# A change to a kernel

A Trainium2 kernel in raw Bass. Each change is traced through the code before it is run; then its result is given, and at the end why.

## The inputs

From the reference program:

~~~python
kernel_name = 'mk_decoder_postln_d1_seqx_r8_2a3434'
~~~

The reference program's inputs, by name, type and shape:

~~~text
x: float32 [4, 256, 256]
ctx_2048: float32 [4, 512, 256]
mask_BxS2_bk0: bool [4, 512]
L0_attn_Wq: float32 [2048, 256]
L0_attn_Wk: float32 [2048, 256]
L0_attn_Wv: float32 [2048, 256]
L0_attn_Wg: float32 [2048, 256]
L0_attn_Wo: float32 [256, 2048]
L0_attn_Ws1: float32 [16, 256]
L0_attn_Ws2: float32 [1024, 16]
L0_attn_bs2: float32 [1024]
L0_attn_g_norm_weight: float32 [128]
L0_ffn_router_weight: float32 [256]
L0_ffn_router_bias: float32 [1]
L0_ffn_w1: float32 [256, 1024]
L0_ffn_b1: float32 [1024]
L0_ffn_w2: float32 [1024, 256]
L0_ffn_b2: float32 [256]
~~~

## The kernel

This version passes the check below. Parts that the changes do not touch are left out, as marked.

~~~python
import numpy as np
import concourse.bass as bass
from concourse import mybir
from contextlib import ExitStack
F32 = mybir.dt.float32
F32R = mybir.dt.float32r
U8 = mybir.dt.uint8
I32 = mybir.dt.int32
ALU = mybir.AluOpType
ACT = mybir.ActivationFunctionType
AX = mybir.AxisListType.X
B, T, D = 4, 256, 256
H, DK, M, R = 16, 128, 64, 16
S2 = 512
DFF = 1024
P = 128
KT = D // P
TT = T // P
PAIRS = H // 2
UNITS = PAIRS * B
MT = S2 // P
FT = DFF // P
CLAMP = 32.0
EPS = 1e-5
NEG = -1e30
C_COS, C_SIN, C_TRI, C_ID, C_ONES, C_ONECOL, C_HALF, C_END = 0, 256, 512, 640, 768, 896, 897, 905
V_GN, V_B1, V_RW, V_RB, V_B2, V_END = 0, 1, 9, 265, 266, 522
W_QK, W_S, W_END = 1024, KT * 1024, KT * 1024 + 128
def decoder_layer(nc, x_tok, x_feat, w_pairs, wo_pairs, ws1, consts, vectors, ctx_feat, ctx_tok,
                  mask, w1, w2, out):
    ctx = ExitStack()
    with ctx:
        def sb(name, shape, dt=F32):
            return ctx.enter_context(nc.sbuf_tensor(name, shape, dt))
        def sem(name):
            return ctx.enter_context(nc.semaphore(name))
        con = sb("con", [P, C_END])
        vec = sb("vec", [P, V_END])
# ... lines 39 to 43 left out
        acc = sb("acc", [P, B * TT, D])
        xh = sb("xh", [P, KT, B * T], F32R)
        xl = sb("xl", [P, KT, B * T], F32R)
# ... lines 47 to 52 left out
        woh = sb("woh", [P, 2, D], F32R)
        wol = sb("wol", [P, 2, D], F32R)
# ... lines 55 to 85 left out
        ogh = sb("ogh", [P, 4, P], F32R)
        ogl = sb("ogl", [P, 4, P], F32R)
# ... lines 88 to 95 left out
        w1h, w1l = wh, wl
        w2s = sb("w2s", [P, FT, D])
        halfrb = sb("halfrb", [P, 1])
        bn1, bn2, bn3 = (sb(n, [P, TT, 6]) for n in ("bn1", "bn2", "bn3"))
        st1, st2, st3 = (sb(n, [P, 5, TT]) for n in ("st1", "st2", "st3"))
        mean1, var1, root1 = (sb(n, [P, B, TT]) for n in ("mean1", "var1", "root1"))
        mean2, var2, root2 = (sb(n, [P, B, TT]) for n in ("mean2", "var2", "root2"))
        mean3, var3, root3 = (sb(n, [P, B, TT]) for n in ("mean3", "var3", "root3"))
# ... lines 104 to 108 left out
        pinv = sb("pinv", [P, B, TT])
        pval = sb("pval", [P, B, TT])
        probT = sb("probT", [P, TT, MT, P])
        x2h = woh[:, :, :].rearrange("p k (a t) -> p k a t", a=TT)
        x2l = wol[:, :, :].rearrange("p k (a t) -> p k a t", a=TT)
        rprod = sb("rprod", [P, TT, D])
        rz, rt, rw = (sb(n, [P, B, TT]) for n in ("rz", "rt", "rw"))
        hT = w1raw[:, :, :].rearrange("p k (f t) -> p (k f) t", t=T)
        yb = sb("yb", [P, TT, D])
        res = sb("res", [P, B, TT, D])
        ps = ctx.enter_context(nc.psum_tensor("ps", [P, 8, 512], F32))
        ps_q, ps_k, ps_c = ps[:, 0, :], ps[:, 1, :], ps[:, 1, 0:256]
        ps_vg, ps_o, ps_wo = ps[:, 2:4, :], ps[:, 2, :], ps[:, 3, :]
# ... lines 122 to 132 left out
        pe_q, pe_k, pe_s, pe_vg, pe_est, pe_c, pe_a, pe_p, pe_qet, pe_w2, pe_o, pe_ogt, pe_wo = (
            sem("pe_" + n) for n in ("q", "k", "s", "vg", "est", "c", "a", "p", "qet", "w2", "o", "ogt", "wo"))
# ... lines 135 to 138 left out
        ve_sum, ve_gate, ve_enz, ve_wt, ve_acc = (sem("ve_" + n) for n in ("sum", "gate", "enz", "wt", "acc"))
# ... lines 140 to 142 left out
        stored = sem("stored")
# ... lines 144 to 147 left out
        t_sc, t_max, t_nmax, t_prob = (sem("t_" + n) for n in ("sc", "max", "nmax", "prob"))
        t_pT, t_pTs = sem("t_pT"), (sem("t_pTs0"), sem("t_pTs1"))
        t_pinv, t_pval, t_r, t_x2p, t_bn2, t_st2, t_mean2, t_var2, t_root2, t_x2 = (
            sem("t_" + n) for n in ("pinv", "pval", "r", "x2p", "bn2", "st2", "mean2", "var2", "root2", "x2"))
        t_x2T, t_x2h, t_x2l, t_rprod, t_rz, t_rt, t_rw = (sem("t_" + n) for n in ("x2T", "x2h", "x2l", "rprod", "rz", "rt", "rw"))
        t_h, t_gelu = sem("t_h"), sem("t_gelu")
        t_y, t_yb, t_x3, t_bn3, t_st3, t_mean3, t_var3, t_root3, t_out = (
            sem("t_" + n) for n in ("y", "yb", "x3", "bn3", "st3", "mean3", "var3", "root3", "out"))
# ... lines 156 to 161 left out
        def after(eng, semaphore, count):
            if not isinstance(count, int) or count > 0:
                eng.wait_ge(semaphore, count)
        def over_main(eng, step):
            step(0, 0, 0)
            with eng.Fori(0, PAIRS - 1) as i:
                for b in range(1, B):
                    step(4 * i + b, i, b)
                step(4 * i + 4, i + 1, 0)
            for b in range(1, B):
                step(4 * (PAIRS - 1) + b, PAIRS - 1, b)
        SCORE_BANK, H_BANK, Y_BANK = (1, 0), (7, 6, 2), (5, 5, 1, 5)
        def is_last(u):
            return isinstance(u, int) and u == UNITS - 1
        def is_first(u):
            return isinstance(u, int) and u == 0
        def has_next_pair(p):
            return not (isinstance(p, int) and p == PAIRS - 1)
        with nc.Block() as block:
            @block.sync
            def _(sp):
# ... lines 183 to 197 left out
                sp.dma_start(ctxt[:, :, :, :], ctx_tok).then_inc(ld_tail, 16)
                sp.dma_start(w1raw[:, :, :], w1).then_inc(ld_tail, 16)
                sp.dma_start(w2s[:, :, :], w2).then_inc(ld_tail, 16)
                with sp.Fori(1, PAIRS) as i:
                    sp.wait_ge(w_qk, i)
                    sp.wait_ge(w_vg, i)
                    sp.wait_ge(w_s, i)
                    sp.dma_start(wraw[:, :], w_pairs[bass.ds(i, 1)].rearrange("a p c -> (a p) c")).then_inc(ld_w, 16)
                    sp.wait_ge(w_wo, i)
                    sp.dma_start(woraw[:, :, :], wo_pairs[bass.ds(i, 1)].rearrange("a p h d -> (a p) h d")).then_inc(ld_wo, 16)
                for b in range(B):
                    sp.wait_ge(t_out, b + 1)
                    sp.dma_start(out[:, b, :, :], res[:, b, :, :]).then_inc(stored, 16)
                sp.wait_ge(stored, 16 * B)
            @block.tensor
            def _(pe):
                def passes(o, pairs, first=True, last=True):
                    ops = [x for (ah, al, bh, bl) in pairs for x in ((ah, bh), (ah, bl), (al, bh))]
                    for n, (a, b) in enumerate(ops):
                        mm = pe.matmul(o, a, b, start=first and n == 0, stop=last and n == len(ops) - 1)
                    return mm
# ... lines 219 to 322 left out
                def project_out(u, p, b):
# ... lines 324 to 335 left out
                            pe.wait_ge(ve_gate, u + 3)
                    else:
                        pe.wait_ge(ve_acc, u)
                    for tt in range(TT):
                        mm = passes(ps_wo[:, tt * D:(tt + 1) * D], [(ogh[:, 2 * tt + h, :], ogl[:, 2 * tt + h, :], woh[:, h, :], wol[:, h, :]) for h in range(2)])
                    mm.then_inc(pe_wo, 1)
                def slot_inner(c):
                    bank, t = S1_CHUNKS[c]
                    passes(ps[:, bank, 0:t.stop - t.start], [(ws1h[:, k, :], ws1l[:, k, :], xh[:, k, t], xl[:, k, t]) for k in range(KT)]).then_inc(s1_mm, 1)
                pe.wait_ge(x_ok, 1)
                project_qk(0, 0, 0)
# ... lines 347 to 361 left out
                def turn_x1(b):
                    pe.wait_ge(t_x1, b + 1)
                    if b == 0:
                        pe.wait_ge(ve_qcos, UNITS)
                    else:
                        pe.wait_ge(t_prob, TT * b)
                    for tt in range(TT):
                        for k in range(KT):
                            mm = pe.transpose(ps[:, 0, (tt * KT + k) * P:(tt * KT + k + 1) * P], acc[:, b * TT + tt, k * P:(k + 1) * P], ident)
                    mm.then_inc(t_x1T, 1)
                def memory_scores(b, tt):
                    pe.wait_ge(t_x1Ts, b + 1)
                    if b == 0 and tt == 0:
                        pe.wait_ge(ve_enz, UNITS)
                        pe.wait_ge(mask_ok, 1)
                    if b > 0:
                        pe.wait_ge(t_prob, TT * b)
                    o = ps[:, SCORE_BANK[tt], :]
                    pe.matmul(o, one_r[:, :], mneg[:, b, :], start=True, stop=False)
                    for k in range(KT):
                        mm = pe.matmul(o, x1T[:, tt, k, :], ctxf[:, b, k, :], start=False, stop=(k == KT - 1))
                    mm.then_inc(t_sc, 1)
                def turn_memory(b):
                    pe.wait_ge(t_prob, TT * b + TT)
                    if b == 0:
                        pe.wait_ge(ve_acc, UNITS - 1)
                        pe.wait_ge(ve_wt, 2 * UNITS)
                    elif b == 1:
                        pe.wait_ge(ve_acc, UNITS)
                    for tt in range(TT):
                        for m in range(MT):
                            mm = pe.transpose(ps[:, 3 + tt, m * P:(m + 1) * P], prob[:, tt, m * P:(m + 1) * P], ident)
                    mm.then_inc(t_pT, 1)
                def readout(b):
                    for tt in range(TT):
                        pe.wait_ge(t_pTs[tt], b + 1)
                        if tt == 0 and b in (1, 2):
                            pe.wait_ge(t_yb, b)
                        for m in range(MT):
                            mm = pe.matmul(ps[:, 5, tt * D:(tt + 1) * D], probT[:, tt, m, :], ctxt[:, b, m, :], start=(m == 0), stop=(m == MT - 1))
                    mm.then_inc(t_r, 1)
                def turn_x2(b):
                    pe.wait_ge(t_x2, b + 1)
                    for k in range(KT):
                        for tt in range(TT):
                            mm = pe.transpose(ps[:, 6, (k * TT + tt) * P:(k * TT + tt + 1) * P], acc[:, b * TT + tt, k * P:(k + 1) * P], ident)
                    mm.then_inc(t_x2T, 1)
                def hidden(b):
                    pe.wait_ge(t_x2l, b + 1)
                    if b == 0:
                        pe.wait_ge(w1_ok, 2)
                        pe.wait_ge(ve_og, UNITS)
                        pe.wait_ge(ve_ogl, UNITS)
                    for f in range(FT):
                        after(pe, t_gelu, FT * b + f - 2 if f > 2 else FT * b)
                        c = slice(f * P, (f + 1) * P)
                        passes(ps[:, H_BANK[f % 3], 0:T], [(w1h[:, k, c], w1l[:, k, c], x2h[:, k, :, :].rearrange("p a t -> p (a t)"),
                               x2l[:, k, :, :].rearrange("p a t -> p (a t)")) for k in range(KT)]).then_inc(t_h, 1)
                def down(b):
                    pe.wait_ge(t_gelu, FT * b + FT)
                    if Y_BANK[b] == 5:
                        pe.wait_ge(t_x2p, b + 1)
                    else:
                        pe.wait_ge(t_prob, TT * B)
                    for tt in range(TT):
                        for f in range(FT):
                            mm = pe.matmul(ps[:, Y_BANK[b], tt * D:(tt + 1) * D], hT[:, f, tt * P:(tt + 1) * P], w2s[:, f, :], start=(f == 0), stop=(f == FT - 1))
                    mm.then_inc(t_y, 1)
                def step(u, p, b):
                    nb = (b + 1) % B
                    np_ = p + 1 if b == B - 1 and has_next_pair(p) else p
# ... lines 433 to 460 left out
                turn_outputs(UNITS - 1)
                memory_scores(1, 0)
                memory_scores(1, 1)
                project_out(UNITS - 1, PAIRS - 1, B - 1)
                turn_x2(0)
                for b in range(2):
                    hidden(b)
                    down(b)
                    turn_memory(b + 1)
                    turn_x1(b + 2)
                    readout(b + 1)
                    memory_scores(b + 2, 0)
                    turn_x2(b + 1)
                    memory_scores(b + 2, 1)
                hidden(2)
                turn_memory(3)
                readout(3)
                down(2)
                turn_x2(3)
                hidden(3)
                down(3)
            @block.scalar
            def _(act):
                def copy(o, i):
                    return act.activation(o, i, ACT.Copy)
                def swap(n, src, dst, done, ready, used):
                    act.wait_ge(ready, n + 1)
                    after(act, used, n)
                    copy(dst[0:64, :], src[64:128, :])
                    copy(dst[64:128, :], src[0:64, :]).then_inc(done, 1)
                def exp_slots(n):
                    act.wait_ge(ve_sc, n + 1)
# ... lines 493 to 556 left out
                act.wait_ge(s1_full, 3)
                copy(s1[:, T:B * T], s1_raw[:, T:B * T]).then_inc(s1_cp, 1)
                def exp_memory(b, tt):
                    act.wait_ge(t_nmax, TT * b + tt + 1)
                    after(act, t_pT, b)
                    act.activation(prob[:, tt, :], ps[:, SCORE_BANK[tt], :], ACT.Exp, bias=nmax[:, b, tt:tt + 1],
                                   scale=float(D) ** -0.5, accum_out=psums[:, b, tt:tt + 1]).then_inc(t_prob, 1)
                def memory_turned(b):
                    act.wait_ge(t_pT, b + 1)
                    after(act, t_r, b)
                    copy(probT[:, 0, :, :], ps[:, 3, :].rearrange("p (m t) -> p m t", m=MT)).then_inc(t_pTs[0], 1)
                def x2_turned(b):
                    act.wait_ge(t_x2T, b + 1)
                    after(act, t_h, FT * b)
                    copy(x2h, ps[:, 6, :].rearrange("p (k a t) -> p k a t", k=KT, a=TT)).then_inc(t_x2h, 1)
                def gelu(b):
                    act.wait_ge(t_rz, b + 1)
                    act.activation(rt[:, b, :], rz[:, b, :], ACT.Tanh, bias=halfrb[:, 0:1], scale=0.5).then_inc(t_rt, 1)
                    for f in range(FT):
                        act.wait_ge(t_h, FT * b + f + 1)
                        if f == 0:
                            after(act, t_y, b)
                        act.activation(hT[:, f, :], ps[:, H_BANK[f % 3], 0:T], ACT.Gelu_apprx_tanh,
                                       bias=vec[:, V_B1 + f:V_B1 + f + 1]).then_inc(t_gelu, 1)
                def step(u, p, b):
                    nb = (b + 1) % B
# ... lines 583 to 617 left out
                    if b == 2 and not has_next_pair(p):
# ... lines 619 to 621 left out
                        act.wait_ge(pe_vg, UNITS)
                        copy(w1h[:, :, 512:1024], w1raw[:, :, 512:1024]).then_inc(w1_hi, 1)
                over_main(act, step)
                square(UNITS - 1)
                memory_turned(0)
                outputs_turned(UNITS - 1)
                exp_memory(1, 0)
                exp_memory(1, 1)
                x2_turned(0)
                gelu(0)
                memory_turned(1)
                x2_turned(1)
                gelu(1)
                exp_memory(2, 0)
                exp_memory(2, 1)
                memory_turned(2)
                x2_turned(2)
                exp_memory(3, 0)
                exp_memory(3, 1)
                gelu(2)
                memory_turned(3)
                x2_turned(3)
                gelu(3)
            @block.vector
            def _(ve):
                tri2 = tri.unsqueeze(1).broadcast_to([P, 2, P])
# ... lines 648 to 692 left out
                def gated(u, b):
                    ve.wait_ge(po_rstd, u + 1)
                    ve.wait_ge(ve_gate, u + 1)
                    after(ve, pe_ogt, u)
                    for g in range(4):
                        mm = ve.scalar_tensor_tensor(
                            out=og[:, g, :], in0=ps_o[:, g * P:(g + 1) * P], scalar=rstd[:, g:g + 1],
                            in1=gate[:, b % 2, g // 2, (g % 2) * DK:(g % 2 + 1) * DK], op0=ALU.mult, op1=ALU.mult)
                    mm.then_inc(ve_og, 1)
                def low_outputs(u):
                    ve.wait_ge(ac_ogh, u + 1)
                    after(ve, pe_wo, u)
                    ve.tensor_tensor(ogl[:, :, :], ps_ogt.rearrange("p (a d) -> p a d", a=4), ogh[:, :, :].bitcast(F32), ALU.subtract).then_inc(ve_ogl, 1)
                def accumulate(u, b):
                    ve.wait_ge(pe_wo, u + 1)
                    after(ve, ve_acc, u)
                    a = acc[:, b * TT:(b + 1) * TT, :]
                    ve.tensor_tensor(a, ps_wo.rearrange("p (a d) -> p a d", a=TT), a, ALU.add).then_inc(ve_acc, 1)
                def low_qk(p):
                    ve.wait_ge(w_hi, p + 1)
                    ve.tensor_tensor(wl[:, :, 0:512], raw_tiles[:, :, 0:512],
                                     wh[:, :, 0:512].bitcast(F32), ALU.subtract).then_inc(w_qk, 1)
                def low_ws2(p):
                    ve.wait_ge(ws_hi, p + 1)
                    ve.tensor_tensor(ws2[64:128, :], wraw[64:128, W_S:W_END], ws2[64:128, :].bitcast(F32), ALU.subtract).then_inc(w_s, 1)
                def low_wo(p):
                    ve.wait_ge(wo_hi, p + 1)
                    ve.scalar_tensor_tensor(out=wol[:, :, :], in0=woraw[:, :, :], scalar=gn[:, 0:1], in1=woh[:, :, :].bitcast(F32),
                                            op0=ALU.mult, op1=ALU.subtract).then_inc(w_wo, 1)
# ... lines 722 to 754 left out
                ve.tensor_scalar(halfrb[:, :], vec[:, V_RB:V_RB + 1], 0.5, None, ALU.mult)
                ve.tensor_scalar(gn[:, :], vec[:, V_GN:V_GN + 1], 0.5, None, ALU.mult).then_inc(gn_ok, 1)
                ve.wait_ge(ld_xt, 16)
                ve.wait_ge(gn_ok, 1)
                def moments(b, eps, bn, st, mean, var, s_bn, s_st, s_mean, s_var):
                    for tt in range(TT):
                        ins = ve.bn_stats(bn[:, tt, :], acc[:, b * TT + tt, :])
                    ins.then_inc(s_bn, 1)
                    ve.wait_ge(s_bn, b + 1)
                    ve.tensor_tensor(st[:, 0, :], bn[:, :, 1], bn[:, :, 4], ALU.add)
                    ve.tensor_tensor(st[:, 1, :], bn[:, :, 1], bn[:, :, 4], ALU.subtract)
                    ve.tensor_tensor(st[:, 2, :], bn[:, :, 2], bn[:, :, 5], ALU.add).then_inc(s_st, 1)
                    ve.wait_ge(s_st, b + 1)
                    ve.tensor_scalar(mean[:, b, :], st[:, 0, :], 0.5, None, ALU.mult)
                    ve.scalar_tensor_tensor(out=st[:, 3, :], in0=st[:, 1, :], scalar=0.25, in1=st[:, 1, :], op0=ALU.mult, op1=ALU.mult)
                    ve.tensor_scalar(st[:, 4, :], st[:, 2, :], 1.0 / D, eps, ALU.mult, ALU.add).then_inc(s_mean, 1)
                    ve.wait_ge(s_mean, b + 1)
                    ve.tensor_tensor(var[:, b, :], st[:, 3, :], st[:, 4, :], ALU.add).then_inc(s_var, 1)
                def normalise(b, dst, mean, root, s_root, s_out):
                    ve.wait_ge(s_root, b + 1)
                    for tt in range(TT):
                        ins = ve.tensor_scalar(dst(tt), acc[:, b * TT + tt, :], mean[:, b, tt:tt + 1], root[:, b, tt:tt + 1], ALU.subtract, ALU.mult)
                    ins.then_inc(s_out, 1)
                def in_place(b):
                    return lambda tt: acc[:, b * TT + tt, :]
                def moments_x1(b):
                    ve.wait_ge(ve_acc, UNITS - B + b + 1)
                    moments(b, EPS, bn1, st1, mean1, var1, t_bn1, t_st1, t_mean1, t_var1)
                def norm_x1(b):
                    normalise(b, in_place(b), mean1, root1, t_root1, t_x1)
                def x1_turned(b):
                    ve.wait_ge(t_x1T, b + 1)
                    after(ve, t_sc, TT * b)
                    ve.tensor_copy(x1T[:, :, :, :], ps[:, 0, :].rearrange("p (a k t) -> p a k t", a=TT, k=KT)).then_inc(t_x1Ts, 1)
                def max_memory(b, tt):
                    ve.wait_ge(t_sc, TT * b + tt + 1)
                    ve.tensor_reduce(smax[:, b, tt:tt + 1], ps[:, SCORE_BANK[tt], :], AX, ALU.max).then_inc(t_max, 1)
                    ve.wait_ge(t_max, TT * b + tt + 1)
                    ve.tensor_scalar(nmax[:, b, tt:tt + 1], smax[:, b, tt:tt + 1], -float(D) ** -0.5, None, ALU.mult).then_inc(t_nmax, 1)
                def memory_turned(b):
                    ve.wait_ge(t_pT, b + 1)
                    after(ve, t_r, b)
                    ve.tensor_copy(probT[:, 1, :, :], ps[:, 4, :].rearrange("p (m t) -> p m t", m=MT)).then_inc(t_pTs[1], 1)
                    ve.wait_ge(t_prob, TT * b + TT)
                    ve.reciprocal(pinv[:, b, :], psums[:, b, :]).then_inc(t_pinv, 1)
                    ve.wait_ge(t_pinv, b + 1)
                    ve.tensor_scalar(pval[:, b, :], pinv[:, b, :], valid[:, b:b + 1], None, ALU.mult).then_inc(t_pval, 1)
                def add_memory(b):
                    ve.wait_ge(t_r, b + 1)
                    ve.wait_ge(t_pval, b + 1)
                    for tt in range(TT):
                        ins = ve.scalar_tensor_tensor(out=acc[:, b * TT + tt, :], in0=ps[:, 5, tt * D:(tt + 1) * D], scalar=pval[:, b, tt:tt + 1],
                                                      in1=acc[:, b * TT + tt, :], op0=ALU.mult, op1=ALU.add)
                    ins.then_inc(t_x2p, 1)
                    ve.wait_ge(t_x2p, b + 1)
                    moments(b, EPS, bn2, st2, mean2, var2, t_bn2, t_st2, t_mean2, t_var2)
                def norm_x2(b):
                    normalise(b, in_place(b), mean2, root2, t_root2, t_x2)
                def router(b):
                    ve.wait_ge(t_x2, b + 1)
                    ve.tensor_tensor(rprod[:, :, :], acc[:, b * TT:(b + 1) * TT, :], vec[:, V_RW:V_RW + D].unsqueeze(1).broadcast_to([P, TT, D]), ALU.mult).then_inc(t_rprod, 1)
                    ve.wait_ge(t_rprod, b + 1)
                    ve.tensor_reduce(rz[:, b, :], rprod[:, :, :], AX, ALU.add).then_inc(t_rz, 1)
                def low_x2(b):
                    ve.wait_ge(t_x2h, b + 1)
                    after(ve, t_h, FT * b)
                    ve.tensor_tensor(x2l, ps[:, 6, :].rearrange("p (k a t) -> p k a t", k=KT, a=TT), x2h.bitcast(F32),
                                     ALU.subtract).then_inc(t_x2l, 1)
                def add_ffn(b):
                    ve.wait_ge(t_rt, b + 1)
                    ve.tensor_scalar(rw[:, b, :], rt[:, b, :], 0.25, 0.25, ALU.mult, ALU.add).then_inc(t_rw, 1)
                    ve.wait_ge(t_y, b + 1)
                    b2 = vec[:, V_B2:V_B2 + D].unsqueeze(1).broadcast_to([P, TT, D])
                    ve.tensor_tensor(yb[:, :, :], ps[:, Y_BANK[b], :].rearrange("p (a d) -> p a d", a=TT), b2, ALU.add).then_inc(t_yb, 1)
                    ve.wait_ge(t_yb, b + 1)
                    ve.wait_ge(t_rw, b + 1)
                    for tt in range(TT):
                        ins = ve.scalar_tensor_tensor(out=acc[:, b * TT + tt, :], in0=yb[:, tt, :], scalar=rw[:, b, tt:tt + 1], in1=acc[:, b * TT + tt, :],
                                                      op0=ALU.mult, op1=ALU.add)
                    ins.then_inc(t_x3, 1)
                    ve.wait_ge(t_x3, b + 1)
                    moments(b, EPS / 4, bn3, st3, mean3, var3, t_bn3, t_st3, t_mean3, t_var3)
                def norm_out(b):
                    normalise(b, lambda tt: res[:, b, tt, :], mean3, root3, t_root3, t_out)
                def step(u, p, b):
                    nb = (b + 1) % B
                    if not is_first(u):
# ... lines 842 to 886 left out
                        low_wo(p)
                over_main(ve, step)
                mean_square(UNITS - 1)
                moments_x1(2)
                gated(UNITS - 1, B - 1)
                memory_turned(0)
                x1_turned(1)
                add_memory(0)
                low_outputs(UNITS - 1)
                max_memory(1, 0)
                norm_x2(0)
                max_memory(1, 1)
                low_x2(0)
                router(0)
                accumulate(UNITS - 1, B - 1)
                moments_x1(3)
                norm_x1(2)
                norm_x1(3)
                for b in range(2):
                    add_ffn(b)
                    memory_turned(b + 1)
                    x1_turned(b + 2)
                    norm_out(b)
                    add_memory(b + 1)
                    max_memory(b + 2, 0)
                    norm_x2(b + 1)
                    low_x2(b + 1)
                    max_memory(b + 2, 1)
                    router(b + 1)
                memory_turned(3)
                add_memory(3)
                norm_x2(3)
                low_x2(3)
                router(3)
                add_ffn(2)
                norm_out(2)
                add_ffn(3)
                norm_out(3)
            @block.gpsimd
            def _(po):
                sin2 = sin.unsqueeze(1).broadcast_to([P, 2, T])
                def rotate(n):
                    po.wait_ge(ac_swk, n + 1)
                    after(po, po_kr, n)
                    po.tensor_tensor(ksin[:, :].rearrange("p (h t) -> p h t", h=2), swk[:, :].rearrange("p (h t) -> p h t", h=2), sin2, ALU.mult).then_inc(po_ksin, 1)
                    po.wait_ge(ve_qcos, n + 1)
                    po.wait_ge(ve_qsin, n + 1)
                    after(po, pe_a, n)
# ... lines 935 to 938 left out
                def inverse_root(u):
                    po.wait_ge(ve_ze, u + 1)
                    after(po, ve_og, u)
                    po.tensor_tensor(rstd[:, :], ze[:, :], con[:, C_HALF:C_HALF + 4], ALU.pow).then_inc(po_rstd, 1)
# ... lines 943 to 949 left out
                def step(u, p, b):
                    if not is_first(u):
                        inverse_root(u - 1)
                    if b >= 2 and not has_next_pair(p):
                        root(b - 2, var1, root1, t_var1, t_root1)
                    po.wait_ge(ve_mx, u + 1)
                    after(po, ac_exp, u)
                    po.tensor_tensor(okm[:, :].rearrange("p (g m) -> p g m", g=4), ok[:, :].rearrange("p (g m) -> p g m", g=4),
                                     mx[:, :].unsqueeze(2).broadcast_to([P, 4, M]), ALU.subtract).then_inc(po_okm, 1)
                    po.wait_ge(ac_exp, u + 1)
                    after(po, pe_qet, u)
                    po.tensor_tensor(qe[:, :, :], ee[:, :].rearrange("p (a m) -> p a m", a=TT),
                                     enz[:, :].rearrange("p (a m) -> p a m", a=TT), ALU.mult).then_inc(po_qe, 1)
                    if not is_last(u):
                        rotate(u + 1)
                    if b == 2 and has_next_pair(p):
                        low_vg(p + 1)
                    if b >= 2 and not has_next_pair(p):
                        low_w1(b - 2)
                def low_w1(half):
                    c = slice(half * 512, (half + 1) * 512)
                    po.wait_ge(w1_hi, half + 1)
                    po.tensor_tensor(w1l[:, :, c], w1raw[:, :, c], w1h[:, :, c].bitcast(F32), ALU.subtract).then_inc(w1_ok, 1)
                def root(b, var, out_root, ready, done):
                    po.wait_ge(ready, b + 1)
                    po.tensor_tensor(out_root[:, b, :], var[:, b, :], con[:, C_HALF:C_HALF + TT], ALU.pow).then_inc(done, 1)
                over_main(po, step)
                inverse_root(UNITS - 1)
                root(2, var1, root1, t_var1, t_root1)
                root(0, var2, root2, t_var2, t_root2)
                root(3, var1, root1, t_var1, t_root1)
                for b in range(2):
                    root(b, var3, root3, t_var3, t_root3)
                    root(b + 1, var2, root2, t_var2, t_root2)
                root(3, var2, root2, t_var2, t_root2)
                root(2, var3, root3, t_var3, t_root3)
                root(3, var3, root3, t_var3, t_root3)
def _constants():
    inv_freq = (np.float32(1.0) / np.float32(10000.0) ** (np.arange(0, DK, 2, dtype=np.float32) / np.float32(DK))).astype(np.float32)
    ang = (inv_freq[:, None] * np.arange(T, dtype=np.float32)[None, :]).astype(np.float32).astype(np.float64)
    con = np.zeros((P, C_END), np.float32)
# ... lines 991 to 998 left out
def kernel(x, ctx_2048, mask_BxS2_bk0, L0_attn_Wq, L0_attn_Wk, L0_attn_Wv, L0_attn_Wg, L0_attn_Wo, L0_attn_Ws1,
# ... lines 1000 to 1038 left out
    aps = [nc.dram_tensor(n, a.shape, mybir.dt.from_np(a.dtype), kind="ExternalInput").ap() for n, a in arrays.items()]
    out = nc.dram_tensor("out", (P, B, TT, D), F32, kind="ExternalOutput").ap()
# ... lines 1041 to 1044 left out
~~~

## The check

Each version is built for the chip and then run in the instruction-level simulator with its race detector on. The run must end, and the outputs must be finite and agree with the reference within bounds. A version can fail by a data race, a semaphore race, a deadlock, NaN or inf, wrong values, a read of memory that it has not written, or a refusal by the build. The simulator fills memory that was never written with NaN and refuses most reads of bytes that still belong to an earlier tile. The race detector takes semaphore waits and drains, with what follows from them, as order. Queue order serves between TensorE's matmuls and transposes, except in the row-tile case below; on another engine it does not order a compute instruction's write after an earlier compute instruction's read, whatever the distance. It also counts as data races, when nothing orders them, two engines on one PSUM bank and 32-partition quadrant, reads included; two matmuls from different row tiles of one tiling mode into one bank and quadrant; and two Pool instructions in which different Q7 cores both read or both write the same 16 partitions, the cores being counted from each operand's start partition. A wait on an engine's compute instruction covers its earlier compute instructions. Most reads of SBUF or PSUM bytes last written under another tensor's name are refused, padding included.

## Change 1, to the kernel above

~~~diff
--- before.py
+++ after.py
@@ -114,7 +114,6 @@
         rprod = sb("rprod", [P, TT, D])
         rz, rt, rw = (sb(n, [P, B, TT]) for n in ("rz", "rt", "rw"))
         hT = w1raw[:, :, :].rearrange("p k (f t) -> p (k f) t", t=T)
-        yb = sb("yb", [P, TT, D])
         res = sb("res", [P, B, TT, D])
         ps = ctx.enter_context(nc.psum_tensor("ps", [P, 8, 512], F32))
         ps_q, ps_k, ps_c = ps[:, 0, :], ps[:, 1, :], ps[:, 1, 0:256]
@@ -170,7 +169,8 @@
                 step(4 * i + 4, i + 1, 0)
             for b in range(1, B):
                 step(4 * (PAIRS - 1) + b, PAIRS - 1, b)
-        SCORE_BANK, H_BANK, Y_BANK = (1, 0), (7, 6, 2), (5, 5, 1, 5)
+        SCORE_BANK, H_BANK = (1, 0), (3, 7, 2, 6)
+        OUT_PARTS = [(b, slice(0, TT)) for b in range(B - 1)] + [(B - 1, slice(tt, tt + 1)) for tt in range(TT)]
         def is_last(u):
             return isinstance(u, int) and u == UNITS - 1
         def is_first(u):
@@ -205,10 +205,10 @@
                     sp.dma_start(wraw[:, :], w_pairs[bass.ds(i, 1)].rearrange("a p c -> (a p) c")).then_inc(ld_w, 16)
                     sp.wait_ge(w_wo, i)
                     sp.dma_start(woraw[:, :, :], wo_pairs[bass.ds(i, 1)].rearrange("a p h d -> (a p) h d")).then_inc(ld_wo, 16)
-                for b in range(B):
-                    sp.wait_ge(t_out, b + 1)
-                    sp.dma_start(out[:, b, :, :], res[:, b, :, :]).then_inc(stored, 16)
-                sp.wait_ge(stored, 16 * B)
+                for n, (b, tiles) in enumerate(OUT_PARTS):
+                    sp.wait_ge(t_out, n + 1)
+                    sp.dma_start(out[:, b, tiles, :], res[:, b, tiles, :]).then_inc(stored, 16)
+                sp.wait_ge(stored, 16 * len(OUT_PARTS))
             @block.tensor
             def _(pe):
                 def passes(o, pairs, first=True, last=True):
@@ -336,8 +336,9 @@
                             pe.wait_ge(ve_gate, u + 3)
                     else:
                         pe.wait_ge(ve_acc, u)
+                    bank = 4 if is_last(u) else 3
                     for tt in range(TT):
-                        mm = passes(ps_wo[:, tt * D:(tt + 1) * D], [(ogh[:, 2 * tt + h, :], ogl[:, 2 * tt + h, :], woh[:, h, :], wol[:, h, :]) for h in range(2)])
+                        mm = passes(ps[:, bank, tt * D:(tt + 1) * D], [(ogh[:, 2 * tt + h, :], ogl[:, 2 * tt + h, :], woh[:, h, :], wol[:, h, :]) for h in range(2)])
                     mm.then_inc(pe_wo, 1)
                 def slot_inner(c):
                     bank, t = S1_CHUNKS[c]
@@ -382,21 +383,25 @@
                         mm = pe.matmul(o, x1T[:, tt, k, :], ctxf[:, b, k, :], start=False, stop=(k == KT - 1))
                     mm.then_inc(t_sc, 1)
                 def turn_memory(b):
-                    pe.wait_ge(t_prob, TT * b + TT)
                     if b == 0:
                         pe.wait_ge(ve_acc, UNITS - 1)
                         pe.wait_ge(ve_wt, 2 * UNITS)
-                    elif b == 1:
-                        pe.wait_ge(ve_acc, UNITS)
                     for tt in range(TT):
+                        pe.wait_ge(t_prob, TT * b + tt + 1)
+                        if b > 0 and tt == 0:
+                            pe.wait_ge(t_gelu, FT * (b - 1) + 2)
+                        if b == 1 and tt == 1:
+                            pe.wait_ge(ve_acc, UNITS)
+                        if b > 1 and tt == 1:
+                            pe.wait_ge(t_x3, b - 1)
                         for m in range(MT):
                             mm = pe.transpose(ps[:, 3 + tt, m * P:(m + 1) * P], prob[:, tt, m * P:(m + 1) * P], ident)
-                    mm.then_inc(t_pT, 1)
+                        mm.then_inc(t_pT, 1)
                 def readout(b):
                     for tt in range(TT):
                         pe.wait_ge(t_pTs[tt], b + 1)
-                        if tt == 0 and b in (1, 2):
-                            pe.wait_ge(t_yb, b)
+                        if tt == 0:
+                            after(pe, t_x2p, b)
                         for m in range(MT):
                             mm = pe.matmul(ps[:, 5, tt * D:(tt + 1) * D], probT[:, tt, m, :], ctxt[:, b, m, :], start=(m == 0), stop=(m == MT - 1))
                     mm.then_inc(t_r, 1)
@@ -413,20 +418,19 @@
                         pe.wait_ge(ve_og, UNITS)
                         pe.wait_ge(ve_ogl, UNITS)
                     for f in range(FT):
-                        after(pe, t_gelu, FT * b + f - 2 if f > 2 else FT * b)
                         c = slice(f * P, (f + 1) * P)
-                        passes(ps[:, H_BANK[f % 3], 0:T], [(w1h[:, k, c], w1l[:, k, c], x2h[:, k, :, :].rearrange("p a t -> p (a t)"),
-                               x2l[:, k, :, :].rearrange("p a t -> p (a t)")) for k in range(KT)]).then_inc(t_h, 1)
-                def down(b):
-                    pe.wait_ge(t_gelu, FT * b + FT)
-                    if Y_BANK[b] == 5:
-                        pe.wait_ge(t_x2p, b + 1)
-                    else:
-                        pe.wait_ge(t_prob, TT * B)
-                    for tt in range(TT):
-                        for f in range(FT):
-                            mm = pe.matmul(ps[:, Y_BANK[b], tt * D:(tt + 1) * D], hT[:, f, tt * P:(tt + 1) * P], w2s[:, f, :], start=(f == 0), stop=(f == FT - 1))
-                    mm.then_inc(t_y, 1)
+                        mm = passes(ps[:, H_BANK[f // 2], (f % 2) * T:(f % 2 + 1) * T],
+                               [(w1h[:, k, c], w1l[:, k, c], x2h[:, k, :, :].rearrange("p a t -> p (a t)"),
+                                 x2l[:, k, :, :].rearrange("p a t -> p (a t)")) for k in range(KT)])
+                        if f % 2 == 1:
+                            mm.then_inc(t_h, 1)
+                def down(b, tt, tiles=range(FT)):
+                    bank = 5 if b == B - 1 and tt == 0 else 4
+                    for f in tiles:
+                        pe.wait_ge(t_gelu, FT * b + f + 1)
+                        mm = pe.matmul(ps[:, bank, tt * D:(tt + 1) * D], hT[:, f, tt * P:(tt + 1) * P], w2s[:, f, :], start=(f == 0), stop=(f == FT - 1))
+                    if tiles[-1] == FT - 1 and (tt == TT - 1 or b == B - 1):
+                        mm.then_inc(t_y, 1)
                 def step(u, p, b):
                     nb = (b + 1) % B
                     np_ = p + 1 if b == B - 1 and has_next_pair(p) else p
@@ -461,24 +465,27 @@
                 turn_outputs(UNITS - 1)
                 memory_scores(1, 0)
                 memory_scores(1, 1)
+                turn_x2(0)
                 project_out(UNITS - 1, PAIRS - 1, B - 1)
-                turn_x2(0)
-                for b in range(2):
+                for b in range(B - 1):
                     hidden(b)
-                    down(b)
                     turn_memory(b + 1)
-                    turn_x1(b + 2)
+                    if b + 2 < B:
+                        turn_x1(b + 2)
                     readout(b + 1)
-                    memory_scores(b + 2, 0)
-                    turn_x2(b + 1)
-                    memory_scores(b + 2, 1)
-                hidden(2)
-                turn_memory(3)
-                readout(3)
-                down(2)
-                turn_x2(3)
-                hidden(3)
-                down(3)
+                    down(b, 0)
+                    if b + 2 < B:
+                        down(b, 1)
+                        turn_x2(b + 1)
+                        memory_scores(b + 2, 0)
+                        memory_scores(b + 2, 1)
+                    else:
+                        down(b, 1, range(FT // 2))
+                        turn_x2(b + 1)
+                        down(b, 1, range(FT // 2, FT))
+                hidden(B - 1)
+                down(B - 1, 0)
+                down(B - 1, 1)
             @block.scalar
             def _(act):
                 def copy(o, i):
@@ -558,25 +565,26 @@
                 copy(s1[:, T:B * T], s1_raw[:, T:B * T]).then_inc(s1_cp, 1)
                 def exp_memory(b, tt):
                     act.wait_ge(t_nmax, TT * b + tt + 1)
-                    after(act, t_pT, b)
+                    if b > 0:
+                        act.wait_ge(t_pT, TT * (b - 1) + tt + 1)
                     act.activation(prob[:, tt, :], ps[:, SCORE_BANK[tt], :], ACT.Exp, bias=nmax[:, b, tt:tt + 1],
                                    scale=float(D) ** -0.5, accum_out=psums[:, b, tt:tt + 1]).then_inc(t_prob, 1)
                 def memory_turned(b):
-                    act.wait_ge(t_pT, b + 1)
+                    act.wait_ge(t_pT, TT * b + 1)
                     after(act, t_r, b)
                     copy(probT[:, 0, :, :], ps[:, 3, :].rearrange("p (m t) -> p m t", m=MT)).then_inc(t_pTs[0], 1)
                 def x2_turned(b):
                     act.wait_ge(t_x2T, b + 1)
-                    after(act, t_h, FT * b)
+                    after(act, t_h, FT // 2 * b)
                     copy(x2h, ps[:, 6, :].rearrange("p (k a t) -> p k a t", k=KT, a=TT)).then_inc(t_x2h, 1)
                 def gelu(b):
                     act.wait_ge(t_rz, b + 1)
                     act.activation(rt[:, b, :], rz[:, b, :], ACT.Tanh, bias=halfrb[:, 0:1], scale=0.5).then_inc(t_rt, 1)
                     for f in range(FT):
-                        act.wait_ge(t_h, FT * b + f + 1)
+                        act.wait_ge(t_h, (FT * b + f) // 2 + 1)
                         if f == 0:
                             after(act, t_y, b)
-                        act.activation(hT[:, f, :], ps[:, H_BANK[f % 3], 0:T], ACT.Gelu_apprx_tanh,
+                        act.activation(hT[:, f, :], ps[:, H_BANK[f // 2], (f % 2) * T:(f % 2 + 1) * T], ACT.Gelu_apprx_tanh,
                                        bias=vec[:, V_B1 + f:V_B1 + f + 1]).then_inc(t_gelu, 1)
                 def step(u, p, b):
                     nb = (b + 1) % B
@@ -628,20 +636,14 @@
                 exp_memory(1, 0)
                 exp_memory(1, 1)
                 x2_turned(0)
-                gelu(0)
-                memory_turned(1)
-                x2_turned(1)
-                gelu(1)
-                exp_memory(2, 0)
-                exp_memory(2, 1)
-                memory_turned(2)
-                x2_turned(2)
-                exp_memory(3, 0)
-                exp_memory(3, 1)
-                gelu(2)
-                memory_turned(3)
-                x2_turned(3)
-                gelu(3)
+                for b in range(B - 1):
+                    gelu(b)
+                    memory_turned(b + 1)
+                    x2_turned(b + 1)
+                    if b + 2 < B:
+                        exp_memory(b + 2, 0)
+                        exp_memory(b + 2, 1)
+                gelu(B - 1)
             @block.vector
             def _(ve):
                 tri2 = tri.unsqueeze(1).broadcast_to([P, 2, P])
@@ -704,10 +706,11 @@
                     after(ve, pe_wo, u)
                     ve.tensor_tensor(ogl[:, :, :], ps_ogt.rearrange("p (a d) -> p a d", a=4), ogh[:, :, :].bitcast(F32), ALU.subtract).then_inc(ve_ogl, 1)
                 def accumulate(u, b):
+                    src = ps[:, 4, :] if is_last(u) else ps_wo
                     ve.wait_ge(pe_wo, u + 1)
                     after(ve, ve_acc, u)
                     a = acc[:, b * TT:(b + 1) * TT, :]
-                    ve.tensor_tensor(a, ps_wo.rearrange("p (a d) -> p a d", a=TT), a, ALU.add).then_inc(ve_acc, 1)
+                    ve.tensor_tensor(a, src.rearrange("p (a d) -> p a d", a=TT), a, ALU.add).then_inc(ve_acc, 1)
                 def low_qk(p):
                     ve.wait_ge(w_hi, p + 1)
                     ve.tensor_tensor(wl[:, :, 0:512], raw_tiles[:, :, 0:512],
@@ -756,23 +759,24 @@
                 ve.tensor_scalar(gn[:, :], vec[:, V_GN:V_GN + 1], 0.5, None, ALU.mult).then_inc(gn_ok, 1)
                 ve.wait_ge(ld_xt, 16)
                 ve.wait_ge(gn_ok, 1)
-                def moments(b, eps, bn, st, mean, var, s_bn, s_st, s_mean, s_var):
-                    for tt in range(TT):
+                def moments(b, eps, bn, st, mean, var, s_bn, s_st, s_mean, s_var, n=None, tiles=slice(0, TT)):
+                    n = b if n is None else n
+                    for tt in range(tiles.start, tiles.stop):
                         ins = ve.bn_stats(bn[:, tt, :], acc[:, b * TT + tt, :])
                     ins.then_inc(s_bn, 1)
-                    ve.wait_ge(s_bn, b + 1)
-                    ve.tensor_tensor(st[:, 0, :], bn[:, :, 1], bn[:, :, 4], ALU.add)
-                    ve.tensor_tensor(st[:, 1, :], bn[:, :, 1], bn[:, :, 4], ALU.subtract)
-                    ve.tensor_tensor(st[:, 2, :], bn[:, :, 2], bn[:, :, 5], ALU.add).then_inc(s_st, 1)
-                    ve.wait_ge(s_st, b + 1)
-                    ve.tensor_scalar(mean[:, b, :], st[:, 0, :], 0.5, None, ALU.mult)
-                    ve.scalar_tensor_tensor(out=st[:, 3, :], in0=st[:, 1, :], scalar=0.25, in1=st[:, 1, :], op0=ALU.mult, op1=ALU.mult)
-                    ve.tensor_scalar(st[:, 4, :], st[:, 2, :], 1.0 / D, eps, ALU.mult, ALU.add).then_inc(s_mean, 1)
-                    ve.wait_ge(s_mean, b + 1)
-                    ve.tensor_tensor(var[:, b, :], st[:, 3, :], st[:, 4, :], ALU.add).then_inc(s_var, 1)
-                def normalise(b, dst, mean, root, s_root, s_out):
-                    ve.wait_ge(s_root, b + 1)
-                    for tt in range(TT):
+                    ve.wait_ge(s_bn, n + 1)
+                    ve.tensor_tensor(st[:, 0, tiles], bn[:, tiles, 1], bn[:, tiles, 4], ALU.add)
+                    ve.tensor_tensor(st[:, 1, tiles], bn[:, tiles, 1], bn[:, tiles, 4], ALU.subtract)
+                    ve.tensor_tensor(st[:, 2, tiles], bn[:, tiles, 2], bn[:, tiles, 5], ALU.add).then_inc(s_st, 1)
+                    ve.wait_ge(s_st, n + 1)
+                    ve.tensor_scalar(mean[:, b, tiles], st[:, 0, tiles], 0.5, None, ALU.mult)
+                    ve.scalar_tensor_tensor(out=st[:, 3, tiles], in0=st[:, 1, tiles], scalar=0.25, in1=st[:, 1, tiles], op0=ALU.mult, op1=ALU.mult)
+                    ve.tensor_scalar(st[:, 4, tiles], st[:, 2, tiles], 1.0 / D, eps, ALU.mult, ALU.add).then_inc(s_mean, 1)
+                    ve.wait_ge(s_mean, n + 1)
+                    ve.tensor_tensor(var[:, b, tiles], st[:, 3, tiles], st[:, 4, tiles], ALU.add).then_inc(s_var, 1)
+                def normalise(b, dst, mean, root, s_root, s_out, n=None, tiles=slice(0, TT)):
+                    ve.wait_ge(s_root, (b if n is None else n) + 1)
+                    for tt in range(tiles.start, tiles.stop):
                         ins = ve.tensor_scalar(dst(tt), acc[:, b * TT + tt, :], mean[:, b, tt:tt + 1], root[:, b, tt:tt + 1], ALU.subtract, ALU.mult)
                     ins.then_inc(s_out, 1)
                 def in_place(b):
@@ -792,7 +796,7 @@
                     ve.wait_ge(t_max, TT * b + tt + 1)
                     ve.tensor_scalar(nmax[:, b, tt:tt + 1], smax[:, b, tt:tt + 1], -float(D) ** -0.5, None, ALU.mult).then_inc(t_nmax, 1)
                 def memory_turned(b):
-                    ve.wait_ge(t_pT, b + 1)
+                    ve.wait_ge(t_pT, TT * b + 2)
                     after(ve, t_r, b)
                     ve.tensor_copy(probT[:, 1, :, :], ps[:, 4, :].rearrange("p (m t) -> p m t", m=MT)).then_inc(t_pTs[1], 1)
                     ve.wait_ge(t_prob, TT * b + TT)
@@ -817,25 +821,33 @@
                     ve.tensor_reduce(rz[:, b, :], rprod[:, :, :], AX, ALU.add).then_inc(t_rz, 1)
                 def low_x2(b):
                     ve.wait_ge(t_x2h, b + 1)
-                    after(ve, t_h, FT * b)
+                    after(ve, t_h, FT // 2 * b)
                     ve.tensor_tensor(x2l, ps[:, 6, :].rearrange("p (k a t) -> p k a t", k=KT, a=TT), x2h.bitcast(F32),
                                      ALU.subtract).then_inc(t_x2l, 1)
-                def add_ffn(b):
+                def router_weight(b):
                     ve.wait_ge(t_rt, b + 1)
                     ve.tensor_scalar(rw[:, b, :], rt[:, b, :], 0.25, 0.25, ALU.mult, ALU.add).then_inc(t_rw, 1)
-                    ve.wait_ge(t_y, b + 1)
-                    b2 = vec[:, V_B2:V_B2 + D].unsqueeze(1).broadcast_to([P, TT, D])
-                    ve.tensor_tensor(yb[:, :, :], ps[:, Y_BANK[b], :].rearrange("p (a d) -> p a d", a=TT), b2, ALU.add).then_inc(t_yb, 1)
+                    ve.wait_ge(t_rw, b + 1)
+                    ve.wait_ge(t_x2l, b + 1)
+                    for tt in range(TT):
+                        a = acc[:, b * TT + tt, :]
+                        ins = ve.scalar_tensor_tensor(out=a, in0=vec[:, V_B2:V_B2 + D], scalar=rw[:, b, tt:tt + 1], in1=a, op0=ALU.mult, op1=ALU.add)
+                    ins.then_inc(t_yb, 1)
+                def add_ffn(n):
+                    b, tiles = OUT_PARTS[n]
+                    ve.wait_ge(t_y, n + 1)
                     ve.wait_ge(t_yb, b + 1)
-                    ve.wait_ge(t_rw, b + 1)
-                    for tt in range(TT):
-                        ins = ve.scalar_tensor_tensor(out=acc[:, b * TT + tt, :], in0=yb[:, tt, :], scalar=rw[:, b, tt:tt + 1], in1=acc[:, b * TT + tt, :],
-                                                      op0=ALU.mult, op1=ALU.add)
+                    for tt in range(tiles.start, tiles.stop):
+                        bank, a = 5 if b == B - 1 and tt == 0 else 4, acc[:, b * TT + tt, :]
+                        ins = ve.scalar_tensor_tensor(out=a, in0=ps[:, bank, tt * D:(tt + 1) * D], scalar=rw[:, b, tt:tt + 1], in1=a, op0=ALU.mult, op1=ALU.add)
                     ins.then_inc(t_x3, 1)
-                    ve.wait_ge(t_x3, b + 1)
-                    moments(b, EPS / 4, bn3, st3, mean3, var3, t_bn3, t_st3, t_mean3, t_var3)
-                def norm_out(b):
-                    normalise(b, lambda tt: res[:, b, tt, :], mean3, root3, t_root3, t_out)
+                def moments_x3(n):
+                    b, tiles = OUT_PARTS[n]
+                    ve.wait_ge(t_x3, n + 1)
+                    moments(b, EPS / 4, bn3, st3, mean3, var3, t_bn3, t_st3, t_mean3, t_var3, n, tiles)
+                def norm_out(n):
+                    b, tiles = OUT_PARTS[n]
+                    normalise(b, lambda tt: res[:, b, tt, :], mean3, root3, t_root3, t_out, n, tiles)
                 def step(u, p, b):
                     nb = (b + 1) % B
                     if not is_first(u):
@@ -887,41 +899,46 @@
                         low_wo(p)
                 over_main(ve, step)
                 mean_square(UNITS - 1)
-                moments_x1(2)
-                gated(UNITS - 1, B - 1)
                 memory_turned(0)
                 x1_turned(1)
+                gated(UNITS - 1, B - 1)
                 add_memory(0)
                 low_outputs(UNITS - 1)
+                norm_x2(0)
                 max_memory(1, 0)
-                norm_x2(0)
+                moments_x1(2)
                 max_memory(1, 1)
                 low_x2(0)
+                norm_x1(2)
+                accumulate(UNITS - 1, B - 1)
                 router(0)
-                accumulate(UNITS - 1, B - 1)
                 moments_x1(3)
-                norm_x1(2)
                 norm_x1(3)
-                for b in range(2):
-                    add_ffn(b)
+                for b in range(B - 1):
                     memory_turned(b + 1)
-                    x1_turned(b + 2)
-                    norm_out(b)
+                    if b + 2 < B:
+                        x1_turned(b + 2)
                     add_memory(b + 1)
-                    max_memory(b + 2, 0)
+                    router_weight(b)
                     norm_x2(b + 1)
-                    low_x2(b + 1)
-                    max_memory(b + 2, 1)
                     router(b + 1)
-                memory_turned(3)
-                add_memory(3)
-                norm_x2(3)
-                low_x2(3)
-                router(3)
-                add_ffn(2)
-                norm_out(2)
-                add_ffn(3)
-                norm_out(3)
+                    if b + 2 < B:
+                        add_ffn(b)
+                        low_x2(b + 1)
+                        moments_x3(b)
+                        max_memory(b + 2, 0)
+                        norm_out(b)
+                        max_memory(b + 2, 1)
+                    else:
+                        low_x2(b + 1)
+                        add_ffn(b)
+                        moments_x3(b)
+                        norm_out(b)
+                router_weight(B - 1)
+                for n in range(B - 1, len(OUT_PARTS)):
+                    add_ffn(n)
+                    moments_x3(n)
+                    norm_out(n)
             @block.gpsimd
             def _(po):
                 sin2 = sin.unsqueeze(1).broadcast_to([P, 2, T])
@@ -970,20 +987,20 @@
                     c = slice(half * 512, (half + 1) * 512)
                     po.wait_ge(w1_hi, half + 1)
                     po.tensor_tensor(w1l[:, :, c], w1raw[:, :, c], w1h[:, :, c].bitcast(F32), ALU.subtract).then_inc(w1_ok, 1)
-                def root(b, var, out_root, ready, done):
-                    po.wait_ge(ready, b + 1)
-                    po.tensor_tensor(out_root[:, b, :], var[:, b, :], con[:, C_HALF:C_HALF + TT], ALU.pow).then_inc(done, 1)
+                def root(b, var, out_root, ready, done, n=None, tiles=slice(0, TT)):
+                    po.wait_ge(ready, (b if n is None else n) + 1)
+                    po.tensor_tensor(out_root[:, b, tiles], var[:, b, tiles], con[:, C_HALF:C_HALF + TT][:, tiles], ALU.pow).then_inc(done, 1)
                 over_main(po, step)
                 inverse_root(UNITS - 1)
+                root(0, var2, root2, t_var2, t_root2)
                 root(2, var1, root1, t_var1, t_root1)
-                root(0, var2, root2, t_var2, t_root2)
                 root(3, var1, root1, t_var1, t_root1)
-                for b in range(2):
+                for b in range(B - 1):
+                    root(b + 1, var2, root2, t_var2, t_root2)
                     root(b, var3, root3, t_var3, t_root3)
-                    root(b + 1, var2, root2, t_var2, t_root2)
-                root(3, var2, root2, t_var2, t_root2)
-                root(2, var3, root3, t_var3, t_root3)
-                root(3, var3, root3, t_var3, t_root3)
+                for n in range(B - 1, len(OUT_PARTS)):
+                    b, tiles = OUT_PARTS[n]
+                    root(b, var3, root3, t_var3, t_root3, n, tiles)
 def _constants():
     inv_freq = (np.float32(1.0) / np.float32(10000.0) ** (np.arange(0, DK, 2, dtype=np.float32) / np.float32(DK))).astype(np.float32)
     ang = (inv_freq[:, None] * np.arange(T, dtype=np.float32)[None, :]).astype(np.float32).astype(np.float64)
~~~

### Trace

1. Hunks in order.
- `yb` is dropped. `H_BANK` becomes (3,7,2,6) and `OUT_PARTS` has 5 entries: (0..2, both tiles), (3, tile 0), (3, tile 1).
- The SP store loop runs over 5 parts on `t_out`.
- `project_out` uses bank 4 for u=31.
- `turn_memory` increments `t_pT` per tile, with new waits on `t_gelu`, `ve_acc` and `t_x3`.
- `readout` waits on `t_x2p`.
- `hidden` packs two f per bank, giving 4 `t_h` increments per batch.
- `down(b, tt, tiles)` uses bank 4, or bank 5 for b=3 tt=0.
- PE tail: `turn_x2(0)` now comes before `project_out(31)`, and the loop is rebuilt.
- ACT: per-tile `t_pT` waits, halved `t_h` counts, new tail loop.
- DVE: `accumulate` source, tile slices in `moments`/`normalise`, `router_weight`, `add_ffn(n)`, `moments_x3`, `norm_out(n)`, reordered tail.
- Pool: `root` gets n and tiles, and its calls are reordered.

2. Counts. `t_h`: gelu waits for (8b+f)//2+1. b=0 f=0,1 gives 1, f=7 gives 4, and b=3 f=7 gives 31//2+1=16. `hidden` supplies 4 per batch, 16 in all. `t_pT` reaches 2b+1 after tile 0 and 2b+2 after tile 1; ACT waits 2b+1 and DVE 2b+2. `t_y` gives 1,2,3 for b=0..2, since tt=0 does not increment when b<3, and the first half of `down(2,1)` ends at tile 3, without an increment. Batch 3 then gives 4 and 5. `add_ffn(n)` waits n+1, so all of these agree.

3. Stores and roots. `t_out`, `t_bn3`, `t_st3`, `t_mean3`, `t_var3` and `t_root3` each receive 5 increments, matched by waits n+1 for n=0..4. The final wait is 80, with five DMAs of 16 each.

4. Does the earlier `turn_x2(0)` deadlock? It needs `t_x2`>=1. `norm_x2(0)` follows `add_memory(0)` and `low_outputs(31)`. `low_outputs(31)` needs `ac_ogh` 32 and `pe_wo` 31; `turn_outputs(31)` is issued on PE before this point, and `project_out(30)` lies in unprinted step lines. Pool now runs `root(0, var2...)` directly after `inverse_root(31)`. No printed cycle appears.

5. Bank 4 for `project_out(31)`: was the old content read? `turn_memory(0)` tile 1 was read by DVE `memory_turned(0)`. That read comes ahead of `norm_x2(0)`, whose `t_x2` the PE awaits in `turn_x2(0)`. A wait covers earlier DVE instructions, so the bank is free.

6. What else did the old order provide? Aliases: `x2h = woh[:, :, :].rearrange(...)` and `x2l = wol[:, :, :].rearrange(...)`. `project_out(31)` reads `woh[:, h, :], wol[:, h, :]` as moving operands. ACT's `x2_turned(0)` does `copy(x2h, ps[:, 6, :]...)`, overwriting the same bytes of `woh`.
In the old PE order `project_out(31)` preceded `turn_x2(0)`, so `act.wait_ge(t_x2T, 1)` covered all its reads. In the new order `t_x2T` is incremented before `project_out(31)` is even issued.

7. Could another wait cover it? In `x2_turned(0)`, `after(act, t_h, FT // 2 * b)` has count 0 and emits nothing. Earlier on ACT, `exp_memory(1, 0)` and `exp_memory(1, 1)` need `t_nmax` 3 and 4 and `t_pT` 1 and 2. Those lead to `max_memory(1, *)`, then `t_sc` 4, from `memory_scores(1, 1)`, which precedes `project_out(31)`. `outputs_turned(31)` is unprinted, but it produces the `ac_ogh` that `low_outputs(31)` needs, which comes before `norm_x2(0)`, then `t_x2`, then `turn_x2(0)`, then `project_out(31)`. A wait there on `pe_wo` 32 would be a cycle. Hence ACT reaches the write with no edge from the PE reads, whatever waits the unprinted part of `project_out` holds, since those only delay the reader.

8. The DVE side is the same. `low_x2(0)` writes `x2l`, the bytes of `wol`, after `t_x2h`>=1 alone. `accumulate(31)`, the first holder of `ve.wait_ge(pe_wo, 32)`, stands after `low_x2(0)` in the DVE stream. So `wol` also is overwritten with nothing ordering it after the matmuls. The Trainium architecture overview states that engines run in parallel and synchronise only through semaphores; this is a write-after-read race across engines.

9. Remaining places: `hidden(0)` on bank 3. Its last contents were `turn_memory(0)` tile 0, read by ACT before `t_pTs[0]`. `readout(0)` needed that, and `t_x2l` 1 follows from `t_r` 1. Ordered.

10. `turn_memory(1)` on bank 3 waits `t_gelu` 2, so both gelus of bank 3 are done. For bank 4 it waits `ve_acc` 32. `down(0, 0)` on bank 4 follows `readout(1)`'s wait `t_pTs[1]` 2, so the DVE copy is finished. `turn_memory(2)` and `turn_memory(3)` tile 1 wait `t_x3` 1 and 2, after `add_ffn(0)` and `add_ffn(1)`.

11. Bank 4 at the end: `add_ffn(2)` reads bank 4 on DVE, and `down(3, 1)` writes it on PE. PE's waits there are `t_x2l` 4 and `t_gelu` up to 32. In the last loop trip DVE runs `router(3)`, then `low_x2(3)`, then `add_ffn(2)`. So `t_rz` 4 and `t_x2l` 4 both precede the read, and `gelu(3)` needs only `t_y` 3 from PE. No wait on `t_x3` 3 exists before `down(3, 1)`. That is a second unordered pair on one bank and quadrant. Time would usually separate it, yet nothing orders it.

12. `hT` is `w1raw`: `gelu(0)` writes after `t_h` 1, and PE waited `w1_ok` 2 first. `router_weight` writes `acc` after `t_x2l`, which follows PE's reads in `turn_x2`. Its in0 from `vec` and in1 from `acc` are both SBUF with a [P,1] scalar, a legal form.

13. Weighing: the earliest fault is `x2_turned(0)` writing `woh` (and `low_x2(0)` writing `wol`) without order after `project_out(31)`. It is missing on every schedule and independent of unseen lines. The bank 4 pair comes later. Corrupted weights could also give wrong values, but the race detector should meet the race first. The forecast is a data race.

Verdict before the run: it fails with a data race (chance of passing: 3 in 100).

### Result

The version failed with a data race.

~~~text
RaceCondition: Single-core race (core 0)
WRITE(woh) without proper synchronization with prior op READ(woh) which is PE instruction #2648, but this WRITE is only synchronized with PE instructions through #2639.
Prior Instruction I-1153 :  PE Matmult out=[dt.float32@ps_set+2304:[[4096, 128], [1, 256]]] in=[dt.float32r@woh_set:[[512, 128], [1, 256]], dt.float32r@ogl_set+256:[[512, 128], [1, 128]]] start_tensor_calc=False stop_tensor_calc=False tile_size=(128, 128) tile_position=(0, 0) 
Current Instruction I-2037 : ACT Activation wait:S[t_x2T]>=1 out=[dt.float32r@woh_set:[[512, 128], [1, 512]]] in=[dt.float32@ps_set+3072:[[4096, 128], [1, 512]], 0, 1, 0] func=ActivationFunctionType.Copy  update:S[t_x2h]++1
~~~

## Trying a fix

Steps 6 to 8 found it: I-2037 is `x2_turned(0)` and PE #2648 a matmul of `project_out(31)`; `t_x2T` orders only through #2639. ACT needs `pe_wo` at `UNITS`; `t_x2h` then protects `wol`. Step 11's bank 4 pair needs `t_x3` at 3 before `down(3, 1)`.

~~~diff
--- before.py
+++ after.py
@@ -427,4 +427,6 @@
                 def down(b, tt, tiles=range(FT)):
                     bank = 5 if b == B - 1 and tt == 0 else 4
+                    if b == B - 1 and tt == TT - 1:
+                        pe.wait_ge(t_x3, B - 1)
                     for f in tiles:
                         pe.wait_ge(t_gelu, FT * b + f + 1)
@@ -576,4 +578,6 @@
                 def x2_turned(b):
                     act.wait_ge(t_x2T, b + 1)
+                    if b == 0:
+                        act.wait_ge(pe_wo, UNITS)
                     after(act, t_h, FT // 2 * b)
                     copy(x2h, ps[:, 6, :].rearrange("p (k a t) -> p k a t", k=KT, a=TT)).then_inc(t_x2h, 1)
~~~

`pe_wo` at 32 covers every read of `woh` and `wol`, and `low_x2(0)` inherits it through `t_x2h`. `project_out(31)` needs nothing from `x2_turned(0)`, so no cycle should form. `add_ffn(2)` raises `t_x3` to 3 and needs only `t_y` 3, already issued by PE before `down(3, 1)`. Both waits are one-off and keep the new order. The remaining risk is a race involving left-out step lines that the first stop hid. Chance of passing: 86 in 100.

The patched version passed the check.

The pass shows that the order with both waits satisfies the check; it was not run on a chip. The `pe_wo` wait cures the race. `t_x3` orders step 11's pair, though no run tested it alone. The price is overlap: the copy into `x2h` cannot start before `project_out(31)` ends. Restoring the old PE order there would be another place. The forecast's "needs only `t_y` 3" is wrong: `add_ffn(2)` also waits for `t_yb` 3.

## Why change 1 failed

The rule comes from the skill's architecture overview: engines run in parallel, and only semaphores order them. A wait on a PE matmul or transpose covers the matmuls and transposes that PE issued up to that increment. In the earlier kernel `project_out(31)` preceded `turn_x2(0)`, so the `t_x2T` wait also covered its reads.

A chip could be harmed as well (not run): ACT may replace the weights while the last projection still reads them, which gives wrong sums.

The trace in hindsight. Steps 6 and 7 decided it, and the result confirms step 6's pair. Two details are wrong, and neither touches the verdict. Step 1 calls the `ve_acc` wait in `turn_memory` new, but it was there before and only moved to tile 1. Step 11 says that `gelu(3)` needs only `t_y` 3 from PE, but it also waits for `t_h` 13 to 16.

Step 8's `wol` race has the same cause. The message does not name it, and the patched version orders it through `t_x2h`.

Step 11's second fault stands in the code. The patched version closes it with `pe.wait_ge(t_x3, B - 1)`, a wait for 3, the increment of `add_ffn(2)`. No run showed that fault by itself.

Step 7 inferred from the name that the unprinted `outputs_turned` raises `ac_ogh`. Step 4 left `project_out(30)` to unprinted lines. The message shows that the run got as far as `x2_turned(0)`, and the pass of the patched version rules out a deadlock there.

To carry over. When a change swaps two blocks on one engine, list the other engines' waits on the block that now comes first. For each, check whether it also guarded buffers, aliases included, that the block which now comes second reads or writes.
